# A change to a kernel

A Trainium2 kernel in raw Bass. Each change is traced through the code before it is run; then its result is given, and at the end why.

## The inputs

From the reference program:

~~~python
kernel_name = 'mk_vit_tower_cls_d1_tok_img256_r4_778c12'
~~~

The reference program's inputs, by name, type and shape:

~~~text
x: float32 [32, 1, 224, 224]
cls_tok: float32 [1, 1, 64]
L0_tok_W: float32 [64, 49]
L0_tok_b: float32 [64]
L0_tok_pos: float32 [1, 1024, 64]
L0_attn_dt: float32 [64, 16]
L0_attn_B_w: float32 [16, 64]
L0_attn_C_w: float32 [64, 16]
L0_attn_conv_w: float32 [64, 1, 4]
L0_attn_conv_b: float32 [64]
L0_attn_in_w: float32 [128, 64]
L0_attn_in_b: float32 [128]
L0_attn_out_w: float32 [64, 64]
L0_attn_out_b: float32 [64]
L0_attn_gamma: float32 [64]
L0_attn_beta: float32 [64]
L0_ffn_ln1_w: float32 [64]
L0_ffn_ln2_w: float32 [64]
L0_ffn_wq: float32 [64, 64]
L0_ffn_wk: float32 [32, 64]
L0_ffn_wv: float32 [32, 64]
L0_ffn_wo: float32 [64, 64]
L0_ffn_router_w: float32 [8, 64]
L0_ffn_w1: float32 [8, 170, 64]
L0_ffn_w2: float32 [8, 64, 170]
L0_ffn_w3: float32 [8, 170, 64]
~~~

## The kernel

This version passes the check below. Parts that the changes do not touch are left out, as marked.

~~~python
from contextlib import ExitStack
import concourse.bass as bass
from concourse import mybir
F32 = mybir.dt.float32
BF16 = mybir.dt.bfloat16
F16 = mybir.dt.float16
ALU = mybir.AluOpType
ACT = mybir.ActivationFunctionType
AX_X = mybir.AxisListType.X
P = 128
D = 64
IMG, PATCH = 224, 7
GRID = IMG // PATCH
PIX = PATCH * PATCH
L = GRID * GRID
T = L + 1
TP = T + 1
THIRD = TP // 3
STATE = 16
TAPS = 4
NH, NKV, HD = 4, 2, 16
# ... lines 22 to 30 left out
    kind, e = UNITS[i]
    return e if kind == "e" else NE + e
def unit_rows(i):
    kind, e = UNITS[i]
# ... lines 35 to 43 left out
C_IDENT = 0
C_MEAN = C_IDENT + P
# ... lines 46 to 57 left out
def shape_constants():
# ... lines 59 to 62 left out
    c[:, C_IDENT:C_IDENT + P] = eye
# ... lines 64 to 70 left out
    c[:, C_MASK_K:C_MASK_K + P] = np.where(later.T, MASKED, 0)
# ... lines 72 to 79 left out
    cos, sin = np.cos(freqs).T, np.sin(freqs).T
# ... lines 81 to 95 left out
EARLY, EARLY_END = columns(("vec", 32), ("tok_w", P), ("mean", P), ("pos", TP), ("in_r", P), ("in_p", P),
                           ("dt_w", P), ("b_w", P), ("c_w", P), ("out_w", P))
# ... lines 98 to 100 left out
def lay_out(a):
# ... lines 102 to 112 left out
    laid = {"patches": np.ascontiguousarray(x.reshape(images // 2, 2 * PIX, L))}
# ... lines 114 to 116 left out
    single = {"tok_b": a["L0_tok_b"], "in_b_p": a["L0_attn_in_b"][:D], "in_b_r": a["L0_attn_in_b"][D:],
              "conv_b": a["L0_attn_conv_b"], "out_b": a["L0_attn_out_b"], "gamma": a["L0_attn_gamma"],
              "beta": a["L0_attn_beta"], "ln1": a["L0_ffn_ln1_w"], "ln2": a["L0_ffn_ln2_w"]}
    single.update({f"tap{t}": a["L0_attn_conv_w"][:, 0, t] for t in range(TAPS)})
# ... lines 121 to 126 left out
    put(early, "tok_w", both(a["L0_tok_W"].T))
    put(early, "in_p", both(a["L0_attn_in_w"][:D].T))
    put(early, "in_r", both(a["L0_attn_in_w"][D:].T))
    put(early, "out_w", both(a["L0_attn_out_w"].T))
    for j in range(4):
        put(early, "dt_w", both(a["L0_attn_dt"]), 0, 2 * STATE * j)
        put(early, "b_w", both(a["L0_attn_B_w"].T), 0, 2 * STATE * j)
        put(early, "c_w", both(a["L0_attn_C_w"].T), 2 * STATE * j)
    for b in range(2):
        put(early, "pos", a["cls_tok"].reshape(D, 1), D * b)
        put(early, "pos", a["L0_tok_pos"][0].T, D * b, 1)
# ... lines 138 to 140 left out
    put(late, "qk_w", qk.T)
    put(late, "qk_swapped", qk[swap].T)
    put(late, "v_w", a["L0_ffn_wv"].T)
    for h in range(NH):
        put(late, "o_w", a["L0_ffn_wo"][:, HD * h:HD * (h + 1)].T, 32 * h)
    put(late, "router", both(a["L0_ffn_router_w"].T))
    w2 = a["L0_ffn_w2"]
    for q, places in enumerate(DOWN_LEFT):
        for b, (j, e) in enumerate(places):
            put(late, "w2", w2[2 * q + b, :, :FULL].T, 0, q * P + D * b)
            put(late, "w2", w2[e, :, FULL:].T, LEFT * j, (PAIRS + q) * P + D * b)
    for name in ("w1", "w3"):
        w, raw = a["L0_ffn_" + name], np.zeros((P, SLOTS * P), np.float32)
        for u in range(2):
            for e in range(NE):
                raw[D * u:D * (u + 1), e * P:(e + 1) * P] = w[e, :FULL].T
            for i, experts in enumerate(LEFTOVERS):
                for j, e in enumerate(experts):
                    at = (NE + i) * P + LEFT * j
                    raw[D * u:D * (u + 1), at:at + LEFT] = w[e, FULL:].T
# ... lines 161 to 164 left out
VEC = ["tok_b", "in_b_p", "in_b_r", "conv_b", "out_b", "gamma", "beta", "ln1", "ln2",
       "tap0", "tap1", "tap2", "tap3", "ln_eps", "rms_eps", "bn_a", "bn_b", "eps_product"]
class Chip:
    def __init__(self, nc, ctx, images):
# ... lines 169 to 179 left out
        self.out_w = self.part("early", "out_w")
# ... lines 181 to 195 left out
        self.stats = sb("stats", (images // 2) * 3 * 6)
# ... lines 197 to 204 left out
    def const(self, at, n=P):
        return self.consts[:, at:at + n]
    def v(self, name):
        i = VEC.index(name)
        return self.vec[:, i:i + 1]
QUAD = 4
XP_RING, H_RING, GATE_RING_M, CONV_RING, O_RING, PATCH_RING = 2, 3, 8, 7, 3, 4
FIRST_AT = {-2: range(1, 4), -1: range(4, 8), 0: range(8, 15), 1: range(15, 20), 2: range(20, 27)}
def mix_order(pairs):
    order = []
    for s in range(-2, pairs + QUAD + 1):
        g, r = divmod(s - QUAD - 1, QUAD)
        back = r if 0 <= g < pairs // QUAD else None
        p = QUAD * g
        step = [("embed", s + 2), ("mean", s + 1), ("scale", s)]
        step += {0: [("decay", g)], 2: [("c", p + 2), ("out", p), ("out", p + 1), ("gated", p + 2), ("gated", p + 3),
                     ("take_out", p), ("take_out", p + 1)],
                 3: [("out", p + 2), ("out", p + 3), ("take_out", p + 2), ("take_out", p + 3)]}.get(back, [])
# ... lines 223 to 229 stand in the diff
    return order
FIRST_PRODUCTS = (1, 4, 8, 10, 15, 17, 20, 22)
def mix_slots(pairs):
    products = []
    for kind, x in mix_order(pairs):
        if kind in ("embed", "mean", "res", "xp", "var", "decay", "out"):
            products.append((kind, x))
        elif kind == "scan":
            products.append(("b", x))
        elif kind == "c":
            products += [("c", x), ("c", x + 1)]
        elif kind == "first" and x in FIRST_PRODUCTS:
            products.append((kind, x))
# ... lines 243 to 245 left out
def mix(nc, chip, dram, images):
# ... lines 247 to 250 left out
    with ExitStack() as ctx:
        def sem(name):
            return ctx.enter_context(nc.semaphore(name))
        def ring(name, n, cols=L):
            return [ctx.enter_context(nc.sbuf_tensor(f"{name}{k}", [P, cols], F32)) for k in range(n)]
        patches, h, xc, sq = ring("patches", PATCH_RING), ring("h", H_RING, TP), ring("xc", H_RING), ring("sq", 2)
        xp, gate, xconv = ring("xp", XP_RING, T + TAPS - 1), ring("gate", GATE_RING_M), ring("xconv", CONV_RING)
        o = ring("o", O_RING, TP)
        decay, scan, = ring("decay", 1)[0], ring("scan", 1)[0]
        states = ring("states", 1, T)[0]
        single = ring("single", 1, 16)[0]
        one, f_xc, f_sq, f_gate, f_xp, f_conv, f_decay, f_y, f_o, f_h = (single[:, i:i + 1] for i in range(10))
        ones = bass.AP(single, 0, [[16, P], [0, L]])
        early_loaded, late_loaded = sem("early_loaded"), sem("late_loaded")
        rest_loaded = sem("rest_loaded")
        patches_loaded = [sem(f"patches_loaded{k}") for k in range(PATCH_RING)]
        h_stored = [sem(f"h_stored{k}") for k in range(H_RING)]
# ... lines 268 to 274 stand in the diff
        N_PRESET = 1 + XP_RING + 2 * H_RING + O_RING
        def halves(ap):
            return ap.rearrange("p (c n) -> p c n", c=2)
        def product(key):
            return chip.psum[:, 2 * slot[key]:2 * slot[key] + 2, :]
        def one_column(n):
            return chip.bank[2 * slot["first", n]][:, 0:1]
        block = ctx.enter_context(nc.Block())
        @block.sync
        def _(sp):
            def load(p):
                sp.dma_start(patches[p % PATCH_RING][0:2 * PIX, :], dram["patches"][p])\
                  .then_inc(patches_loaded[p % PATCH_RING], 16)
            sp.dma_start(chip.early[:, 0:EARLY_FIRST], dram["early_weights"][:, 0:EARLY_FIRST]).then_inc(early_loaded, 16)
            load(0)
            sp.dma_start(chip.early[:, EARLY_FIRST:], dram["early_weights"][:, EARLY_FIRST:]).then_inc(rest_loaded, 16)
            for p in range(1, PATCH_RING):
                load(p)
            sp.dma_start(chip.late[:, :], dram["late_weights"]).then_inc(late_loaded, 16)
            sp.dma_start(chip.consts[:, :], dram["shape_consts"]).then_inc(late_loaded, 16)
            for kind, p in order:
                if kind == "embed":
                    sp.wait_ge(s["h_ready"], p + 1)
                    sp.dma_start(bass.AP(h_dram.tensor, p * (2 * D * TP), [[TP, P], [1, TP]]), h[p % H_RING][:, :])\
                      .then_inc(h_stored[p % H_RING], 16)
                    if p + PATCH_RING < pairs:
                        sp.wait_ge(s["embed_ready"], p + 1)
# ... lines 302 to 307 stand in the diff
                sp.wait_ge(h_stored[k], 16 * len(range(k, pairs, H_RING)))
            for k in range(O_RING):
                sp.wait_ge(o_stored[k], 16 * len(range(k, pairs, O_RING)))
            sp.wait_ge(late_loaded, 32)
        @block.gpsimd
        def _(pool):
            pool.memset(one, 1.0).then_inc(preset, 1)
            for k in range(XP_RING):
                pool.memset(xp[k][:, 0:TAPS - 1], 0.0).then_inc(preset, 1)
            for k in range(H_RING):
                pool.memset(h[k][:, T:TP], 0.0).then_inc(preset, 1)
            for k in range(O_RING):
                pool.memset(o[k][:, T:TP], 0.0).then_inc(preset, 1)
            pool.wait_ge(early_loaded, 16)
            for k in range(H_RING):
                pool.tensor_copy(h[k][:, 0:1], chip.pos[:, 0:1]).then_inc(preset, 1)
# ... lines 324 to 329 stand in the diff
                    if x >= 2:
                        act.wait_ge(s["u_ready"], x - 1)
                    act.activation(sq[x % 2][:, :], xc[x % H_RING][:, :], ACT.Square).then_inc(s["sq_ready"], 1)
                elif kind == "var":
                    act.wait_ge(s["var_ready"], x + 1)
                    act.activation(halves(sq[x % 2][:, :]), product(("var", x)), ACT.Ln, bias=chip.v("ln_eps"))\
                       .then_inc(s["log_ready"], 1)
                    act.wait_ge(s["log_ready"], x + 1)
                    act.activation(sq[x % 2][:, :], sq[x % 2][:, :], ACT.Exp, scale=-0.5).then_inc(s["rstd_ready"], 1)
                elif kind == "res":
                    act.wait_ge(s["res_ready"], x + 1)
                    if x >= GATE_RING_M:
                        act.wait_ge(s["out_ready"], x - GATE_RING_M + 1)
                    act.activation(halves(gate[x % GATE_RING_M][:, :]), product(("res", x)), ACT.Silu,
                                   bias=chip.v("in_b_r")).then_inc(s["gate_ready"], 1)
                elif kind == "xp":
                    act.wait_ge(s["xp_summed"], x + 1)
                    act.wait_ge(preset, N_PRESET)
                    if x >= XP_RING:
# ... lines 349 to 354 stand in the diff
                        act.wait_ge(s["carried_ready"], x)
                    act.activation(halves(decay[:, :]), product(("decay", x)), ACT.Exp).then_inc(s["decay_ready"], 1)
                elif kind == "first" and x in (3, 5, 6, 9, 11, 16):
                    act.wait_ge(first, x - 1)
                    if x == 3:
                        ins = act.activation(f_sq, f_xc, ACT.Square)
                    elif x == 5:
                        ins = act.activation(f_sq, one_column(4), ACT.Ln, bias=chip.v("ln_eps"))
                    elif x == 6:
                        ins = act.activation(f_sq, f_sq, ACT.Exp, scale=-0.5)
                    elif x == 9:
                        ins = act.activation(f_gate, one_column(8), ACT.Silu, bias=chip.v("in_b_r"))
                    elif x == 11:
                        ins = act.activation(f_xp, one_column(10), ACT.Identity, bias=chip.v("in_b_p"))
# ... lines 369 to 372 left out
        def _(dve):
            dve.wait_ge(early_loaded, 16)
            dve.tensor_scalar(chip.pos[:, 1:T], chip.pos[:, 1:T], chip.v("tok_b"), None, ALU.add).then_inc(posed, 1)
            dve.wait_ge(posed, 1)
            dve.wait_ge(preset, N_PRESET)
            for kind, x in order:
                if kind == "embed":
                    to = h[x % H_RING][:, 1:T]
                    dve.wait_ge(s["embed_ready"], x + 1)
                    if x >= H_RING:
                        dve.wait_ge(h_stored[x % H_RING], 16 * (x // H_RING))
                    dve.tensor_tensor(halves(to), product(("embed", x)), halves(chip.pos[:, 1:T]), ALU.add)\
                       .then_inc(s["h_ready"], 1)
                elif kind == "mean":
                    dve.wait_ge(s["mean_ready"], x + 1)
                    if x >= H_RING:
                        dve.wait_ge(s["xp_summed"], x - H_RING + 1)
                    dve.tensor_tensor(halves(xc[x % H_RING][:, :]), halves(h[x % H_RING][:, 1:T]),
                                      product(("mean", x)), ALU.subtract).then_inc(s["xc_ready"], 1)
                elif kind == "scale":
                    dve.wait_ge(s["rstd_ready"], x + 1)
                    dve.tensor_tensor(xc[x % H_RING][:, :], xc[x % H_RING][:, :], sq[x % 2][:, :], ALU.mult)\
# ... lines 395 to 406 stand in the diff
                elif kind == "scan":
                    dve.wait_ge(s["decay_ready"], x + 1)
                    dve.wait_ge(first, 18)
                    dve.tensor_tensor_scan(scan[:, :], decay[:, :], ones, f_decay, ALU.mult, ALU.mult)\
                       .then_inc(s["scan_ready"], 1)
                    dve.wait_ge(s["b_ready"], x + 1)
                    dve.wait_ge(s["scan_ready"], x + 1)
                    dve.tensor_tensor(halves(scan[:, :]), halves(scan[:, :]), product(("b", x)), ALU.mult)\
                       .then_inc(s["bx_ready"], 1)
                    dve.wait_ge(s["bx_ready"], x + 1)
                    dve.tensor_tensor_scan(states[:, 1:], ones, scan[:, :], states[:, 0:1], ALU.mult, ALU.add)\
                       .then_inc(s["states_ready"], 1)
                elif kind == "states":
                    dve.wait_ge(s["states_ready"], x + 1)
                    dve.tensor_tensor(scan[:, :], states[:, 0:L], decay[:, :], ALU.mult).then_inc(s["carried_ready"], 1)
                    dve.wait_ge(s["carried_ready"], x + 1)
                    dve.tensor_tensor(states[:, 1:], states[:, 1:], scan[:, :], ALU.subtract).then_inc(s["y_ready"], 1)
                elif kind == "gated":
                    dve.wait_ge(s["c_ready"], x + 1)
# ... lines 426 to 441 stand in the diff
                        ins = dve.bn_stats(chip.stats[:, at:at + 6], to[:, c * THIRD:min((c + 1) * THIRD, T)])
                    ins.then_inc(s["stats_ready"], 1)
                elif kind == "first" and x in (2, 7, 12, 13, 14, 18, 19, 21, 23, 24, 25, 26):
                    dve.wait_ge(first, x - 1)
                    if x == 2:
                        ins = dve.tensor_tensor(f_xc, chip.pos[:, 0:1], one_column(1), ALU.subtract)
                    elif x == 7:
                        ins = dve.tensor_tensor(f_xc, f_xc, f_sq, ALU.mult)
                    elif x == 12:
                        ins = dve.tensor_scalar(f_conv, f_xp, chip.v("tap3"), chip.v("conv_b"), ALU.mult, ALU.add)
                    elif x in (13, 14):
                        ins = dve.tensor_copy(xp[x - 13][:, TAPS - 1:TAPS], f_xp)
                    elif x == 18:
                        ins = dve.tensor_tensor(states[:, 0:1], one_column(17), f_decay, ALU.mult)
                    elif x == 19:
                        ins = dve.tensor_copy(f_y, one_column(17))
                    elif x == 21:
                        ins = dve.tensor_tensor(f_gate, f_gate, one_column(20), ALU.mult)
                    elif x == 23:
                        ins = dve.scalar_tensor_tensor(f_o, one_column(22), chip.v("out_b"), f_conv, ALU.add, ALU.add)
# ... lines 462 to 465 left out
        def _(pe):
            read_by = {"embed": "h_ready", "mean": "xc_ready", "var": "log_ready", "res": "gate_ready",
                       "xp": "xp_ready", "decay": "decay_ready", "b": "bx_ready", "c": "g_ready", "out": "o_ready"}
# ... lines 469 to 476 left out
            def whole(key, w, x):
                to = product(key)
                for c in range(2):
                    ins = pe.matmul(to[:, c, :], w, x[:, c * 512:(c + 1) * 512], start=True, stop=True)
                return ins
            def by_columns(key, w, g):
                to = product(key)
                for c in range(2):
                    for j in range(QUAD):
                        rows = slice(32 * j, 32 * (j + 1))
                        x = xconv[(QUAD * g + j) % CONV_RING]
# ... lines 488 to 491 left out
            for kind, x in order:
                if kind == "embed":
                    pe.wait_ge(patches_loaded[x % PATCH_RING], 16 * (x // PATCH_RING + 1))
                    slot_free((kind, x))
                    whole((kind, x), chip.tok_w[0:2 * PIX], patches[x % PATCH_RING][0:2 * PIX, :])\
                        .then_inc(s["embed_ready"], 1)
                elif kind == "mean":
                    pe.wait_ge(s["h_ready"], x + 1)
                    slot_free((kind, x))
                    whole((kind, x), chip.mean, h[x % H_RING][:, 1:T]).then_inc(s["mean_ready"], 1)
                elif kind == "var":
                    pe.wait_ge(s["sq_ready"], x + 1)
                    slot_free((kind, x))
                    whole((kind, x), chip.mean, sq[x % 2][:, :]).then_inc(s["var_ready"], 1)
                elif kind == "res":
# ... lines 507 to 509 left out
                    whole((kind, x), chip.in_r, xc[x % H_RING][:, :]).then_inc(s["res_ready"], 1)
                elif kind == "xp":
                    pe.wait_ge(s["u_ready"], x + 1)
                    slot_free((kind, x))
                    whole((kind, x), chip.in_p, xc[x % H_RING][:, :]).then_inc(s["xp_summed"], 1)
                elif kind == "decay":
                    pe.wait_ge(s["xconv_ready"], QUAD * (x + 1))
                    slot_free((kind, x))
                    by_columns((kind, x), chip.dt_w, x).then_inc(s["dt_ready"], 1)
                elif kind == "scan":
                    pe.wait_ge(s["xconv_ready"], QUAD * (x + 1))
                    slot_free(("b", x))
                    by_columns(("b", x), chip.b_w, x).then_inc(s["b_ready"], 1)
                elif kind == "c":
                    pe.wait_ge(s["y_ready"], x // QUAD + 1)
                    slot_free(("c", x))
                    slot_free(("c", x + 1))
                    for c in range(2):
                        for p in (x, x + 1):
                            rows = slice(32 * (p % QUAD), 32 * (p % QUAD + 1))
                            ins = pe.matmul(product(("c", p))[:, c, :], chip.c_w[rows],
                                            states[rows, 1 + c * 512:1 + (c + 1) * 512], start=True, stop=True)
                            if c == 1:
                                ins.then_inc(s["c_ready"], 1)
# ... lines 534 to 540 stand in the diff
                              20: (chip.c_w[0:2 * STATE], f_y[0:2 * STATE]), 22: (chip.out_w, f_gate)}[x]
                    pe.wait_ge(first, x - 1)
                    if x >= 8:
                        pe.wait_ge(rest_loaded, 16)
                    slot_free((kind, x))
                    pe.matmul(one_column(x), w, got, start=True, stop=True).then_inc(first, 1)
HI, MID, LO = range(3)
Q_TERMS = (HI, HI, MID, HI, LO, MID)
K_TERMS = (HI, MID, HI, LO, HI, MID)
TERMS = len(Q_TERMS)
SPLIT = TERMS * HD
BIASED = SPLIT + 3
M_COLS = TILES * NH + 1
def max_items():
    items = []
    for tile in range(TILES):
        keys = P * (tile + 1)
        for part, first, n in ((0, 0, min(keys, 512)), (1, 512, keys - 512)):
            if n > 0:
                heads = {P: 4, 2 * P: 2}.get(n, 1)
# ... lines 561 to 571 left out
    tile, _, heads, first, n, _ = MAX_ITEMS[q]
# ... lines 573 to 576 left out
    groups, first = [], 0
# ... lines 578 to 584 left out
def attention_tasks(images):
# ... lines 586 to 588 left out
    def back(kind, m, x, per, n):
        at = m * per + x - n
        return (kind, *divmod(at, per)) if at >= 0 else None
    def earlier(kind, m, n, x=0):
# ... lines 593 to 600 left out
    for q in range(images // 2):
# ... lines 602 to 604 left out
        task("pool", ("add", q, 0), 2.4, at, ("affine", q, 0))
        task("sp", ("store_h2", q, 0), 1.2, at + 0.5, ("add", q, 0), lands=5.0)
        for c in range(3):
            task("pe", ("mean", q, c), 0.62, at + 0.1 + c / 10, ("add", q, 0), ("center", q, c - 1) if c else None)
# ... lines 609 to 619 left out
    for m in range(images):
# ... lines 621 to 623 left out
        for c in range(6):
            task("pe", ("turn", m, c), 0.62, m - 2.75 + c / 9, ("load_hn", m, 0), back("turned", m, c, 6, 1))
            task("dve", ("turned", m, c), 0.43, m - 2.75 + c / 9, ("turn", m, c), back("turned", m, c, 6, 1),
                 earlier("split", m, 1, 1) if c == 0 else None)
        for step in range(5):
            task("pool", ("split", m, step), 2.3, m - 1.9 + step / 10,
                 ("split", m, step - 1) if step else ("turned", m, 5), earlier("split", m, 1, 4), earlier("layout", m, 1))
# ... lines 631 to 633 left out
        for q in range(N_MAX):
# ... lines 635 to 639 left out
            task("pe", ("max", m, q), 0.03 + cols * 0.00042 + 0.06 * masks, order, ("layout", m, 0),
                 back("take", m, q, N_MAX, 2), back("max", m, q, N_MAX, 1))
            task("dve", ("take", m, q), 0.08 + cols * 0.00104, order, ("max", m, q), back("take", m, q, N_MAX, 1))
# ... lines 643 to 647 left out
        for t in range(N_SETS):
            c, j, _, n = SETS[t]
            masked = 2 if P * j >= Q_CHUNKS[c][0] and j < TILES else 0
            for half in range(2):
                x = 2 * t + half
                task("pe", ("score", m, x), 0.02 + 2 * max(n * 0.00042, 0.06) , m + x / (2 * N_SETS),
                     ("place", m, 0) if x == 0 else None, back("exp", m, x, 2 * N_SETS, 2),
                     back("score", m, x, 2 * N_SETS, 1))
                ring = m * N_SETS + t - RING // 2
                freed = ("values", ring // N_SETS, group_of[ring % N_SETS]) if ring >= 0 else None
                task("act", ("exp", m, x), 0.15 + 2 * n * 0.00078, m + x / (2 * N_SETS), ("score", m, x), freed,
                     ("prepare", 0, 5) if m == x == 0 else None,
                     back("exp", m, x, 2 * N_SETS, 1))
                if masked:
                    task("pool", ("clear", m, x), 0.5, m + x / (2 * N_SETS) - 0.5, ("exp", m, x))
        for g, sets in enumerate(VALUE_GROUPS):
# ... lines 664 to 666 left out
            task("pe", ("values", m, g), cost, m + (sets[-1] + 2.5) / N_SETS, ("exp", m, 2 * sets[-1] + 1),
                 *[("clear", m, 2 * t + half) for t in sets if t in DIAGONAL_SETS for half in range(2)],
                 ("take_v", m, 0), back("gather", m, c, 3, 1) if first_of_chunk else None,
                 ("prepare", 0, 3) if m == g == 0 else None,
                 back("values", m, g, n_groups, 1))
        for c in range(3):
            w = Q_CHUNKS[c][1] - Q_CHUNKS[c][0]
            at = m + (LAST_SET[c] + 2.5) / N_SETS
            task("act", ("gather", m, c), 0.1 + w * 0.00083, at - 0.2, ("values", m, group_of[LAST_SET[c]]),
                 back("norm", m, c, 3, 1))
            task("dve", ("norm", m, c), 0.4 + w * 0.0042, at, ("gather", m, c), back("output", m, c, 3, 1))
            task("pe", ("output", m, c), 0.05 + w * 0.00175, at, ("norm", m, c), back("output", m, c, 3, 1))
# ... lines 679 to 684 left out
def attention_plan(images):
# ... lines 686 to 700 left out
    while left:
# ... lines 702 to 722 left out
        for user in users.get(key, ()):
# ... lines 724 to 729 left out
def attend(nc, chip, dram, images):
# ... lines 731 to 736 left out
    with ExitStack() as ctx:
# ... lines 738 to 757 left out
        largest, smallest, scale, peak, diag = (sb(x, n) for x, n in (
            ("largest", 2), ("smallest", 2), ("scale", 2), ("peak", 1), ("diag", 2)))
# ... lines 760 to 769 left out
        MAX_BANKS, SCORE_BANKS, SUM_BANK, SHARED_BANK = (0, 1), (2, 4), 6, 7
# ... lines 771 to 795 left out
        NSPLIT, NSHIFT, SHIFT_DMAS, SPLIT_DMAS, N_CLEARED = 5, 5, 2 * 16, 2 * TERMS * 16, 12
# ... lines 797 to 799 left out
        def _(sp):
# ... lines 801 to 808 left out
            def store_h2(q):
# ... lines 810 to 813 left out
                sp.dma_start(bass.AP(dram["h2"].tensor, images * D * TP + q, [[TP, P], [1, 1]]),
                             pair_h[:, L:T], allow_slow_non_contiguous=True).then_inc(h2_stored, 16)
# ... lines 816 to 848 left out
            def place_shift(m):
# ... lines 850 to 855 left out
                sp.dma_start(split[m % 3][rows, 0:NH, 0:L], bass.AP(tensor, at, [[M_COLS * P, 3], [L, NH], [1, L]]))\
                  .then_inc(shift_placed[m % 3], 16)
                sp.dma_start(split[m % 3][rows, 0:NH, L:TP],
                             bass.AP(tensor, at + NH * L + 30, [[M_COLS * P, 3], [32, NH], [1, 2]]))\
                  .then_inc(shift_placed[m % 3], 16)
            def store_x2(m):
# ... lines 862 to 864 left out
                sp.dma_start(bass.AP(dram["x2"].tensor, (images + m % 2) * D * TP + m // 2, [[TP, D], [1, 1]]),
                             x2[0:D, L:T], allow_slow_non_contiguous=True).then_inc(x2_stored, 16)
# ... lines 867 to 886 left out
        def _(pool):
# ... lines 888 to 902 left out
            def split_shift(m):
                step = m * NSHIFT
# ... lines 905 to 911 left out
                pool.wait_ge(shift_steps, START + step + 2)
                pool.tensor_tensor(shift_rest[:, :], shift_down[:, :], sp3[:, HI, :], ALU.subtract).then_inc(shift_steps, 1)
                pool.tensor_tensor(sp3[:, MID, :], shift_down[:, :], sp3[:, HI, :], ALU.subtract).then_inc(shift_steps, 1)
                pool.wait_ge(shift_steps, START + step + 4)
                pool.tensor_tensor(sp3[:, LO, :], shift_rest[:, :], sp3[:, MID, :], ALU.subtract).then_inc(shift_steps, 1)
            nothing = pool.to_reg(0.0)
            for kind, m, x in plan["pool"]:
# ... lines 919 to 922 left out
                elif kind == "add":
                    pool.wait_ge(affined, START + m + 1)
                    pool.tensor_tensor(pair_h[:, :], pair_h[:, :], pair_xc[:, :], ALU.add).then_inc(added, 1)
                elif kind == "apply":
                    pool.wait_ge(rooted, START + 2 * m + x + 1)
                    to = (pair_z, pair_hn)[x]
                    pool.tensor_tensor(to[:, :], pair_xc[:, :], to[:, :], ALU.mult).then_inc(applied, 1)
                elif x == 0:
                    pool.wait_ge(shared_read, START + use_of["turn", m, 5])
                    pool.tensor_tensor(qk[0:QK, :], by_cos[0:QK, :], by_sin[0:QK, :], ALU.add).then_inc(split_steps, 1)
                elif x == 1:
                    pool.wait_ge(parts_stored, START + 16 * m)
                    pool.tensor_tensor(p3[:, HI, :], by_cos[0:QK, :], by_sin[0:QK, :], ALU.add).then_inc(split_steps, 1)
# ... lines 936 to 944 left out
        def _(act):
# ... lines 946 to 953 left out
            act.activation(var[:, :], var[:, :], ACT.Exp, scale=-0.5).then_inc(batch_power, 1)
            def affine(q):
# ... lines 956 to 958 left out
                act.activation(pair_xc[:, :], pair_xc[:, :], ACT.Identity, scale=chip.v("bn_a"),
                               bias=chip.v("bn_b")).then_inc(affined, 1)
# ... lines 961 to 963 left out
            def logs(q):
# ... lines 965 to 971 left out
                act.activation(pair_z[:, :], pair_var[:, :], ACT.Ln, bias=chip.v("ln_eps"))
                act.activation(pair_hn[:, :], pair_var[:, :], ACT.Ln, scale=1.0 + RMS_EPS, bias=chip.v("eps_product"))\
                   .then_inc(logged, 1)
            def root(q, x):
                act.wait_ge(logged, START + q + 1)
                to = (pair_z, pair_hn)[x]
                act.activation(to[:, :], to[:, :], ACT.Exp, scale=-0.5).then_inc(rooted, 1)
            def exponentials(m, x):
# ... lines 980 to 988 left out
                act.activation(pr[(2 * at + half) % RING][0:keys, :, 0:n], psum[0:keys, b:b + 2, 0:n], ACT.Exp,
                               scale=HD ** -0.5).then_inc(exps, 1)
            def take_v(m):
# ... lines 992 to 996 left out
                got = shared[:, 0:9 * NKV * HD].rearrange("p (t g c) -> p t g c", t=9, g=NKV)
                act.activation(v[m % 2][:, 0:8, :, 0:HD].rearrange("p t g c -> p (t g) c"),
                               got[:, 0:8].rearrange("p t g c -> p (t g) c"), ACT.Copy)
                act.activation(v[m % 2][0:1, 8, :, 0:HD], got[0:1, 8], ACT.Copy).then_inc(shared_read, 1)
# ... lines 1001 to 1029 left out
        def _(dve):
            dve.bn_aggr(own[:, :], chip.stats[:, :].rearrange("p (n s) -> p n s", s=6)).then_inc(batch, 1)
            for w, by in ((chip.qk_w, "ln1"), (chip.qk_swapped, "ln1"), (chip.v_w, "ln1"), (chip.router, "ln2")):
                dve.tensor_scalar(w, w, chip.v(by), None, ALU.mult).then_inc(prepared, 1)
# ... lines 1034 to 1038 left out
            dve.scalar_tensor_tensor(spread[:, :], spread[:, :], spread[:, 0:1], own[:, 1:2], ALU.mult, ALU.add)\
               .then_inc(batch, 1)
            for to, at in ((chip.ident16, C_IDENT), (chip.mask_q16, C_MASK_Q)):
                dve.tensor_copy(to[:, :], chip.const(at)).then_inc(prepared, 1)
            dve.wait_ge(batch_summed, START + 2)
            dve.tensor_scalar(var[:, :], bank[SUM_BANK][:, 0:1], BN_EPS, None, ALU.add).then_inc(batch, 1)
            dve.tensor_copy(chip.spread16[:, :], chip.const(C_SPREAD, 2 * PAIRS * P)).then_inc(prepared, 1)
            dve.wait_ge(batch_power, START + 2)
            dve.tensor_tensor(chip.v("bn_a"), var[:, :], chip.v("gamma"), ALU.mult).then_inc(batch, 1)
            dve.wait_ge(batch, START + 6)
            dve.tensor_tensor(both[:, :], both[:, :], chip.v("bn_a"), ALU.mult).then_inc(batch, 1)
# ... lines 1050 to 1054 left out
            dve.tensor_copy(causal[:, 512 - P:512], chip.const(C_MASK_Q)).then_inc(cleared, 1)
            def prepare(x):
                if x < 2:
# ... lines 1058 to 1060 left out
                    dve.tensor_scalar(w, w, chip.v("ln2"), None, ALU.mult).then_inc(prepared, 1)
# ... lines 1062 to 1064 left out
                    if x == 1:
                        dve.wait_ge(prepared, START + 11)
                        dve.scalar_tensor_tensor(largest[:, :], smallest[:, :], -1.0, largest[:, :], ALU.mult, ALU.max)\
                           .then_inc(prepared, 1)
                elif x == 2:
# ... lines 1070 to 1072 left out
                    dve.tensor_scalar(diag[0:2, :], chip.const(C_IDENT)[0:2, 0:2], peak[0:2, :], None, ALU.mult)\
                       .then_inc(prepared, 1)
                elif x == 3:
# ... lines 1076 to 1079 left out
                    dve.reciprocal(scale[:, :], largest[:, :]).then_inc(prepared, 1)
                    dve.tensor_scalar(chip.unscale[:, :], largest[:, :], 1.0 / (W_TOP * X_SCALE), None, ALU.mult)\
                       .then_inc(prepared, 1)
                    dve.wait_ge(prepared, START + 16)
                    dve.tensor_scalar(scale[:, :], scale[:, :], W_TOP, None, ALU.mult).then_inc(prepared, 1)
                else:
                    k = x - 4
                    to, half, by = (chip.w1, chip.w3)[k], SLOTS * P, scale[:, k:k + 1]
                    dve.wait_ge(prepared, START + 18)
                    dve.tensor_scalar(to[:, 0:half], rows_of[k], by, None, ALU.mult).then_inc(prepared, 1)
                    dve.wait_ge(prepared, START + 19 + 2 * k)
                    dve.scalar_tensor_tensor(to[:, half:], rows_of[k], by, to[:, 0:half], ALU.mult, ALU.subtract)\
# ... lines 1092 to 1100 left out
            def take_turn(m, c):
# ... lines 1102 to 1107 left out
                dve.tensor_tensor(to[0:QK, cols], shared[0:QK, 0:THIRD], chip.const(table, TP)[0:QK, cols], ALU.mult)\
                   .then_inc(shared_read, 1)
            def take_max(m, q):
                tile, h, heads, _, n, part = MAX_ITEMS[q]
                at = m * N_MAX + q
                got = bank[MAX_BANKS[at % 2]]
# ... lines 1114 to 1119 left out
                if diagonal_alone(q):
                    dve.tensor_tensor_reduce(allowed[at % 2][:, 0:n], got[:, 0:n], causal[:, 512 - n:512], 1.0, -3e38,
                                             ALU.add, ALU.max, mx[:, part, col:col + 1]).then_inc(max_taken, 1)
                elif tile < TILES:
                    dve.tensor_reduce(mx[:, part, col:col + (heads - 1) * TILES + 1:TILES],
                                      got[:, 0:heads * n].rearrange("p (h n) -> p h n", h=heads), AX_X, ALU.max)\
                       .then_inc(max_taken, 1)
                else:
                    dve.tensor_reduce(mx[:, part, M_COLS - 1:M_COLS], got[:, 0:n], AX_X, ALU.max).then_inc(max_taken, 1)
# ... lines 1129 to 1133 left out
            def normalize_chunk(m, c):
# ... lines 1135 to 1142 left out
                dve.tensor_tensor(cells, cells, ratio.unsqueeze(2).to_broadcast([P, w // 32, 32]), ALU.mult)\
# ... lines 1144 to 1148 left out
            def add_residual(m, c):
# ... lines 1150 to 1154 left out
                dve.tensor_tensor(x2[0:D, lo:hi], z[m % 2][0:D, lo:hi], shared[0:D, 0:hi - lo], ALU.add)\
# ... lines 1156 to 1174 left out
        def _(pe):
            pe.wait_ge(batch, START + 1)
            pe.matmul(summed[:, 0:2], chip.const(C_HALF), own[:, :], start=True, stop=True).then_inc(batch_summed, 1)
            pe.wait_ge(batch, START + 4)
            pe.matmul(summed[:, 0:1], chip.const(C_HALF), spread[:, :], start=True, stop=True).then_inc(batch_summed, 1)
            def find_peak(x):
                if x == 0:
                    pe.wait_ge(batch, START + 5)
                    pe.wait_ge(prepared, START + 12)
                    pe.transpose(summed[0:2, 0:P], largest[:, :], chip.const(C_IDENT)).then_inc(peaks, 1)
# ... lines 1185 to 1188 left out
            def average(kind, q, c):
# ... lines 1190 to 1194 left out
                pe.matmul(shared[:, 0:THIRD], chip.const(C_MEAN), x[:, c * THIRD:(c + 1) * THIRD],
# ... lines 1196 to 1297 left out
BLOCK = 512
# ... lines 1299 to 1302 left out
GATE_RING = 4
AHEAD_STEPS = 6
N_TILES = L // P
# ... lines 1306 to 1347 left out
def route_and_mix_experts(nc, chip, dram, images):
# ... lines 1349 to 1354 left out
    with ExitStack() as ctx:
# ... lines 1356 to 1363 left out
        base = [sb(f"base{k}", L) for k in range(2)]
        flat = sb("flat", L)
        high, low = sb("high", L, F16), sb("low", L, F16)
        halves = [[sb(f"halves{k}{b}", L, F16) for b in range(2)] for k in range(2)]
        turned = [sb(f"turned{k}", L, BF16) for k in range(2)]
        squares, rms = sb("squares", L), sb("rms", L)
        gate = [sb(f"gate{r}", BLOCK) for r in range(GATE_RING)]
# ... lines 1371 to 1374 left out
        whole = sb("whole", L)
# ... lines 1376 to 1398 left out
        def use(n, step):
            return n * len(E_SHARED) + (len(E_PROLOGUE_SHARED) + E_SHARED.index(step) + 1)
        def use_first(step):
            return E_PROLOGUE_SHARED.index(step) + 1
# ... lines 1403 to 1415 left out
        def _(sp):
# ... lines 1417 to 1419 left out
            def emit(n, c):
                sp.wait_ge(closes, START + n * 2 + c + 1)
                sp.dma_start(bass.AP(dram["out"].tensor, n * (2 * D * T) + c * BLOCK, [[T, P], [1, BLOCK]]),
                             cut(whole, c)).then_inc(stored[c], 16)
            def move(slot):
                for b in range(2):
                    for part, source in enumerate((high, low)):
                        sp.dma_start(halves[slot][b][D * part:D * (part + 1), :], source[D * b:D * (b + 1), :])\
# ... lines 1428 to 1441 left out
            sp.dma_start(bass.AP(dram["out"].tensor, L, [[T, P], [2 * D * T, TAIL], [1, 1]]),
                         whole[:, 0:TAIL], allow_slow_non_contiguous=True).then_inc(tail_stored, 16)
# ... lines 1444 to 1449 left out
        def _(pool):
            pool.memset(wparts[:, :], 0.0).then_inc(cleared, 1)
            pool.wait_ge(loaded[0], START + 32)
            pool.tensor_tensor(base[0][:, :], x2[0][:, 0:L], h2[0][:, 0:L], ALU.add).then_inc(based, 1)
            for i in range(turns):
                for k in range(2):
                    n = 2 * i + k
                    for f in range(BLOCKS):
                        pool.wait_ge(folds, START + n * 2 + (f // 2 - 1))
                        for p in range(1, PAIRS):
# ... lines 1460 to 1462 left out
                            pool.tensor_tensor(added[f][:, :], (weighed[0] if p == 1 else added[f])[:, :],
                                               weighed[p][:, :], ALU.add).then_inc(adds, 1)
                        if f == 0:
# ... lines 1466 to 1468 left out
                            pool.tensor_tensor(base[s][:, :], x2[s][:, 0:L], h2[s][:, 0:L], ALU.add)\
                                .then_inc(based, 1)
        @block.scalar
        def _(act):
            act.wait_ge(cleared, START + 1)
            def prepare(kind, n, slot, times, at):
                if kind == "square":
                    act.wait_ge(loaded[slot], START + times * 32)
                    act.activation(squares[:, :], x2[slot][:, 0:L], ACT.Square).then_inc(squared, 1)
                elif kind == "norm":
                    act.wait_ge(shared_read, START + at)
                    act.activation(rms[:, :], rms[:, :], ACT.Ln, bias=chip.v("rms_eps")).then_inc(rms_ready, 1)
                    act.wait_ge(rms_ready, START + n * 2 + 1)
                    act.activation(rms[:, :], rms[:, :], ACT.Exp, scale=-0.5).then_inc(rms_ready, 1)
# ... lines 1483 to 1489 left out
            def take_gate(n, y):
# ... lines 1491 to 1493 left out
                act.activation(gate[y % GATE_RING][0:held, :], bank[A_BANKS[y % 2]][0:held, :], ACT.Silu,
                               scale=chip.unscale[0:held, 0:1]).then_inc(gates, 1)
# ... lines 1496 to 1522 left out
            act.activation(gate[0][:, 0:N_UNITS * TW], bank[A_BANKS[0]][:, 0:N_UNITS * TW], ACT.Silu,
                           scale=chip.unscale[:, 0:1]).then_inc(tail_gate, 1)
# ... lines 1525 to 1527 left out
        def _(dve):
            dve.wait_ge(cleared, START + 1)
            first_weight = groups(chip.const(C_FIRST, GR * NE))
# ... lines 1531 to 1534 left out
            def choose(pair, x, at):
# ... lines 1536 to 1549 left out
                if x == 1:
                    dve.wait_ge(exp_ready, START + pair + 1)
                    then(dve.tensor_reduce(per_group[:, :], pb, AX_X, ALU.add))
                    then(dve.reciprocal(per_group[:, :], per_group[:, :]), 2)
                elif x == 2:
                    then(dve.tensor_tensor(pb, pb, to_all(per_group), ALU.mult))
                    then(dve.tensor_reduce(best[:, :], pb, AX_X, ALU.max), 2)
                elif x == 3:
                    then(dve.tensor_tensor(oh, pb, to_all(best), ALU.is_equal))
                    then(dve.tensor_tensor(oh, oh, first_weight, ALU.mult), 2)
# ... lines 1560 to 1562 left out
                elif x == 5:
                    then(dve.scalar_tensor_tensor(second[:, :], one_hot[:, :], -2.0, prob[:, :], ALU.mult, ALU.add))
                    then(dve.tensor_reduce(best2[:, :], sc, AX_X, ALU.max), 2)
                elif x == 6:
                    then(dve.tensor_tensor(ot, sc, to_all(best2), ALU.is_equal))
                    then(dve.tensor_tensor(ot, ot, first_weight, ALU.mult), 2)
# ... lines 1569 to 1571 left out
                elif x == 8:
                    then(dve.tensor_tensor(oh, oh, ot, ALU.add))
                    then(dve.tensor_tensor(pb, pb, oh, ALU.mult), 2)
                elif x == 9:
                    then(dve.scalar_tensor_tensor(per_group[:, :], best[:, :], 1e-9, best2[:, :], ALU.add, ALU.add))
                    then(dve.reciprocal(per_group[:, :], per_group[:, :]), 2)
                elif x == 10:
                    then(dve.tensor_tensor(pb, pb, to_all(per_group), ALU.mult))
# ... lines 1580 to 1586 left out
            def prepare(kind, x, pair, slot, at):
# ... lines 1588 to 1592 left out
                elif kind == "flat":
                    dve.wait_ge(rms_ready, START + pair * 2 + 2)
                    dve.tensor_tensor(flat[:, :], x2[slot][:, 0:L], rms[:, :], ALU.mult).then_inc(flat_ready, 1)
                elif x == 0:
                    dve.wait_ge(moved, START + pair * 64)
                    dve.scalar_tensor_tensor(high[:, :], x2[slot][:, 0:L], X_SCALE, rms[:, :], ALU.mult, ALU.mult)\
                       .then_inc(flat_ready, 1)
                else:
                    dve.wait_ge(flat_ready, START + pair * 3 + 2)
                    dve.scalar_tensor_tensor(low[:, :], flat[:, :], X_SCALE, high[:, :], ALU.mult, ALU.subtract)\
                       .then_inc(flat_ready, 1)
            def hide(n, y):
# ... lines 1605 to 1609 left out
                dve.scalar_tensor_tensor(hidden[i][0:held, :], bank[B_BANKS[y % 2]][0:held, :],
                                         chip.unscale[0:held, 1:2], gate[y % GATE_RING][0:held, :],
                                         ALU.mult, ALU.mult).then_inc(hiddens, 1)
            def weigh(n, g, at):
# ... lines 1614 to 1617 left out
                dve.tensor_tensor(weighed[p][:, :], bank[OUT_BANKS[g % 2]], spread[g % 2][:, :], ALU.mult)\
# ... lines 1619 to 1628 left out
            for i in range(turns):
                for k in range(2):
                    n = 2 * i + k
                    for kind, x in E_ORDER:
# ... lines 1633 to 1636 left out
                        elif kind == "close":
# ... lines 1638 to 1640 left out
                            dve.tensor_tensor(cut(whole, x), cut(base[k], x), total[:, :], ALU.add)\
# ... lines 1642 to 1648 left out
            dve.scalar_tensor_tensor(hidden[0][:, 0:N_UNITS * TW], bank[B_BANKS[0]][:, 0:N_UNITS * TW],
                                     chip.unscale[:, 1:2], gate[0][:, 0:N_UNITS * TW], ALU.mult, ALU.mult)\
# ... lines 1651 to 1653 left out
            dve.tensor_tensor(weighed[0][:, 0:PAIRS * TW], bank[OUT_BANKS[0]][:, 0:PAIRS * TW],
                              spread[0][:, 0:PAIRS * TW], ALU.mult).then_inc(tail_weighed, 1)
            dve.wait_ge(tail_weighed, START + 1)
            dve.tensor_reduce(added[0][:, 0:TW], weighed[0][:, 0:PAIRS * TW].rearrange("p (g n) -> p n g", g=PAIRS),
                              AX_X, ALU.add).then_inc(tail_weighed, 1)
# ... lines 1659 to 1661 left out
            dve.tensor_tensor(whole[:, 0:TAIL], base[pairs % 2][:, 0:TAIL], total[:, 0:TAIL], ALU.add)\
               .then_inc(tail_closed, 1)
        @block.tensor
        def _(pe):
            pe.wait_ge(cleared, START + 1)
            def step(kind, x, slot, at, pair):
# ... lines 1668 to 1691 left out
            def up(kind, n, y, slot):
# ... lines 1693 to 1703 left out
                for part in range(2):
                    at = (part * SLOTS + unit_slot(i)) * P
                    ins = pe.matmul(to[0:held, :], weights[:, at:at + held], cut(halves[slot][b], c),
# ... lines 1707 to 1750 left out
            for kind, x in E_PROLOGUE:
                if kind in ("mean", "route", "turn_weights"):
                    step(kind, x, 0, use_first((kind, x)), 0)
# ... lines 1754 to 1759 left out
            for i in range(turns):
                for k in range(2):
                    n = 2 * i + k
                    for kind, x in E_ORDER:
# ... lines 1764 to 1769 left out
                        elif kind == "fold":
                            pe.wait_ge(adds, START + n * (ADDS * BLOCKS) + ADDS * 2 * (x + 1))
                            pe.wait_ge(closes, START + n * 2 + x)
                            for b in range(2):
                                ins = pe.matmul(total[D * b:D * (b + 1), :], chip.const(C_FOLD, D),
                                                added[2 * x + b][:, :], start=True, stop=True)
                            ins.then_inc(folds, 1)
                        elif kind in ("mean", "route", "turn_weights"):
                            step(kind, x, (k + 1) % 2, use(n, (kind, x)), n + 1)
# ... lines 1779 to 1781 left out
            for banks, weights in ((A_BANKS, chip.w1), (B_BANKS, chip.w3)):
                for i in range(N_UNITS):
                    held = unit_rows(i)
                    for b in range(2):
                        first = i * TW + b * TAIL
                        for part in range(2):
                            at = (part * SLOTS + unit_slot(i)) * P
                            ins = pe.matmul(bank[banks[0]][0:held, first:first + TAIL], weights[:, at:at + held],
                                            halves[pairs % 2][b][:, 0:TAIL], start=part == 0, stop=part == 1)
# ... lines 1791 to 1818 left out
            for b in range(2):
                ins = pe.matmul(total[D * b:D * (b + 1), 0:TAIL], chip.const(C_FOLD, D),
# ... lines 1821 to 1827 left out
        chip = Chip(nc, ctx, images)
# ... lines 1829 to 1831 left out
def kernel(**inputs):
# ... lines 1833 to 1840 left out
    dram["out"] = nc.dram_tensor("out", (images // 2, 2, D, T), F32, kind="ExternalOutput").ap()
    build(nc, dram)
    result = run_bass_kernel_spmd(nc, [arrays], core_ids=[0])
    return np.asarray(result.results[0]["out"]).transpose(0, 1, 3, 2).reshape(images, T, D)
~~~

## The check

Each version is built for the chip and then run in the instruction-level simulator with its race detector on. The run must end, and the outputs must be finite and agree with the reference within bounds. A version can fail by a data race, a semaphore race, a deadlock, NaN or inf, wrong values, a read of memory that it has not written, or a refusal by the build. The simulator fills memory that was never written with NaN and refuses most reads of bytes that still belong to an earlier tile.

## Change 1, to the kernel above

~~~diff
--- before.py
+++ after.py
@@ -223,7 +223,8 @@
         step += [("res", s), ("xp", s), ("var", s + 1)]
         step += [("states", g)] if back == 1 else []
         step.append(("conv", s - 1))
-        step += {0: [("scan", g)], 1: [("c", p), ("gated", p), ("gated", p + 1)]}.get(back, [])
+        step += {0: [("scan", g)], 1: [("c", p), ("gated", p), ("gated", p + 1)],
+                 2: [("stats", p), ("stats", p + 1)], 3: [("stats", p + 2), ("stats", p + 3)]}.get(back, [])
         by_group = ("decay", "scan", "states")
         order += [(kind, x) for kind, x in step if 0 <= x < (pairs // QUAD if kind in by_group else pairs)]
         order += [("first", n) for n in FIRST_AT.get(s, ())]
@@ -268,7 +269,7 @@
         o_stored = [sem(f"o_stored{k}") for k in range(O_RING)]
         preset, posed, first = sem("preset"), sem("posed"), sem("first")
         names = """embed_ready h_ready mean_ready xc_ready sq_ready var_ready log_ready rstd_ready u_ready
-            res_ready gate_ready xp_summed xp_ready conv_steps xconv_ready dt_ready decay_ready b_ready
+            res_ready gate_ready xp_summed xp_ready first_tap conv_steps xconv_ready dt_ready decay_ready b_ready
             scan_ready bx_ready states_ready carried_ready y_ready c_ready g_ready out_ready o_ready
             stats_ready""".split()
         s = {name: sem(name) for name in names}
@@ -302,6 +303,7 @@
                         load(p + PATCH_RING)
                 elif kind == "take_out":
                     sp.wait_ge(s["o_ready"], p + 1)
+                    sp.wait_ge(first, 26)
                     sp.dma_start(bass.AP(o_dram.tensor, p * (2 * D * TP), [[TP, P], [1, TP]]), o[p % O_RING][:, :])\
                       .then_inc(o_stored[p % O_RING], 16)
             for k in range(H_RING):
@@ -324,6 +326,12 @@
         @block.scalar
         def _(act):
             act.wait_ge(early_loaded, 16)
+            def start_conv(x):
+                act.wait_ge(s["xp_ready"], x + 1)
+                if x >= CONV_RING:
+                    act.wait_ge(s["out_ready"], x - CONV_RING + 1)
+                act.activation(xconv[x % CONV_RING][:, :], xp[x % XP_RING][:, 1:1 + L], ACT.Identity,
+                               bias=chip.v("conv_b"), scale=chip.v("tap0")).then_inc(s["first_tap"], 1)
             for kind, x in order:
                 if kind == "mean":
                     act.wait_ge(s["xc_ready"], x + 1)
@@ -349,6 +357,19 @@
                         act.wait_ge(s["xconv_ready"], x - XP_RING + 1)
                     act.activation(halves(xp[x % XP_RING][:, TAPS:]), product(("xp", x)), ACT.Identity,
                                    bias=chip.v("in_b_p")).then_inc(s["xp_ready"], 1)
+                    if x > 0:
+                        start_conv(x)
+                elif kind == "conv" and x == 0:
+                    act.wait_ge(first, 14)
+                    start_conv(x)
+                elif kind == "take_out":
+                    to = o[x % O_RING]
+                    act.wait_ge(s["out_ready"], x + 1)
+                    if x >= O_RING:
+                        act.wait_ge(s["stats_ready"], x - O_RING + 1)
+                        act.wait_ge(o_stored[x % O_RING], 16 * (x // O_RING))
+                    act.activation(halves(to[:, 1:T]), product(("out", x)), ACT.Identity, bias=chip.v("out_b"))\
+                       .then_inc(s["o_ready"], 1)
                 elif kind == "decay":
                     act.wait_ge(s["dt_ready"], x + 1)
                     if x >= 1:
@@ -395,12 +416,10 @@
                        .then_inc(s["u_ready"], 1)
                 elif kind == "conv":
                     to, got = xconv[x % CONV_RING], xp[x % XP_RING]
-                    dve.wait_ge(s["xp_ready"], x + 1)
-                    dve.wait_ge(first, 14)
-                    dve.tensor_scalar(to[:, :], got[:, 1:1 + L], chip.v("tap0"), chip.v("conv_b"), ALU.mult, ALU.add)\
-                       .then_inc(s["conv_steps"], 1)
+                    dve.wait_ge(s["first_tap"], x + 1)
                     for t in range(1, TAPS):
-                        dve.wait_ge(s["conv_steps"], x * (TAPS - 1) + t)
+                        if t > 1:
+                            dve.wait_ge(s["conv_steps"], x * (TAPS - 2) + t - 1)
                         dve.scalar_tensor_tensor(to[:, :], got[:, t + 1:t + 1 + L], chip.v(f"tap{t}"), to[:, :],
                                                  ALU.mult, ALU.add)\
                            .then_inc(s["conv_steps" if t < TAPS - 1 else "xconv_ready"], 1)
@@ -426,16 +445,9 @@
                     dve.wait_ge(s["gate_ready"], x + 1)
                     g = gate[x % GATE_RING_M][:, :]
                     dve.tensor_tensor(halves(g), product(("c", x)), halves(g), ALU.mult).then_inc(s["g_ready"], 1)
-                elif kind == "take_out":
+                elif kind == "stats":
                     to = o[x % O_RING]
-                    dve.wait_ge(s["out_ready"], x + 1)
-                    dve.wait_ge(s["xconv_ready"], x + 1)
                     dve.wait_ge(first, 26)
-                    if x >= O_RING:
-                        dve.wait_ge(o_stored[x % O_RING], 16 * (x // O_RING))
-                    dve.scalar_tensor_tensor(halves(to[:, 1:T]), product(("out", x)), chip.v("out_b"),
-                                             halves(xconv[x % CONV_RING][:, :]), ALU.add, ALU.add)\
-                       .then_inc(s["o_ready"], 1)
                     dve.wait_ge(s["o_ready"], x + 1)
                     for c in range(3):
                         at = x * 18 + 6 * c
@@ -534,7 +546,13 @@
                 elif kind == "out":
                     pe.wait_ge(s["g_ready"], x + 1)
                     slot_free((kind, x))
-                    whole((kind, x), chip.out_w, gate[x % GATE_RING_M][:, :]).then_inc(s["out_ready"], 1)
+                    pe.wait_ge(late_loaded, 32)
+                    to = product((kind, x))
+                    for w, got, n in ((chip.const(C_IDENT), xconv[x % CONV_RING], 0),
+                                      (chip.out_w, gate[x % GATE_RING_M], 1)):
+                        for c in range(2):
+                            ins = pe.matmul(to[:, c, :], w, got[:, c * 512:(c + 1) * 512], start=n == 0, stop=n == 1)
+                    ins.then_inc(s["out_ready"], 1)
                 elif kind == "first" and x in FIRST_PRODUCTS:
                     w, got = {1: (chip.mean, chip.pos[:, 0:1]), 4: (chip.mean, f_sq), 8: (chip.in_r, f_xc),
                               10: (chip.in_p, f_xc), 15: (chip.dt_w, f_conv), 17: (chip.b_w, f_conv),
~~~

### Trace

1. Hunks in diff order.
 - `mix_order`: adds `("stats", ...)` at back 2 and 3, after conv in each step.
 - Names: adds semaphore `first_tap`.
 - SP `take_out`: waits `first` 26 before storing `o[p % 3]`.
 - ACT: defines `start_conv(x)`, which reads `xp[x % 2]`, writes `xconv[x % 7]` and increments `first_tap`.
 - ACT branches: after `xp` when `x > 0`; at `conv` when `x == 0`; `take_out` reads product `out`, writes `o`, increments `o_ready`.
 - DVE `conv`: tap 0 removed, waits on `first_tap`; `conv_steps` is now 2 per x.
 - DVE `take_out` becomes `stats`, and its add of xconv is gone.
 - PE `out`: an identity matmul on xconv, then `out_w` on gate, into the two banks of one slot.

2. Stats placement. Back 2 is s = p+7: `take_out` p and p+1, later `stats` p and p+1. Back 3 is s = p+8: `take_out` p+2 and p+3, then their `stats`. Can the ring of 3 lock? For p = 0, `take_out(3)` on ACT waits `stats_ready` 1, given by `stats(0)` one step earlier. `take_out(4)` at s = 11 waits `stats_ready` 2, given at s = 7. It also waits `o_stored[1]` 16, from the store of o(1). No cycle appears.

3. Column 0 of `o`. The lines for first 24 to 26 are partly left out. `dve.wait_ge(first, 26)` stays before `bn_stats`, and SP now has its own wait. The store reads all of `o` only after both waits. The increment on the last `bn_stats` covers the three on the FIFO Vector queue, and it guards the ACT rewrite of `o`.

4. PE `out`. Per bank c, the identity matmul has start true and stop false; then `out_w` has start false and stop true. The order is bank 0, bank 1, bank 0, bank 1. Does one start clear the other partial sum? The Trainium skill's PSUM page says `first_mm` clears only the bank containing the output, and c = 0 and c = 1 are separate banks of 512 fp32. Both partial sums survive. The identity comes from `consts`, loaded under `late_loaded`, and `pe.wait_ge(late_loaded, 32)` requires both DMAs in full. SP issues them without waiting on PE, so no deadlock. The result is xconv + out_w·gate, and ACT adds `out_b`: the same sum as before.

5. Who orders xconv before PE `out`? PE waited `xconv_ready >= QUAD * (g + 1)` for the decay and b products of that group, earlier on its queue. Reuse: `start_conv(x)` waits `out_ready` x-6. For x = 7 that is 1: `out(0)` at s = 7 stands before `xp(7)`. For x = 8 it is 2, also `out(1)` at s = 7. For x = 9 it is 3, `out(2)` at s = 8. For x = 10, `out(3)` is also at s = 8. No cycle: `gated(0)` and `gated(1)` stand at s = 6.

6. `conv_steps`. For t = 2 the wait is 2x+1, for t = 3 it is 2x+2; taps 1 and 2 increment it and tap 3 increments `xconv_ready`. For x = 0: waits 1 and 2. For x = 5: waits 11 and 12 after 10 from earlier. The counts agree.

7. `xp` ring. `xp(x)` on ACT waits `xconv_ready` x-1, so `xp[x % 2]` is rewritten only after conv(x-2) finishes all taps. `start_conv(x)` waits `xp_ready` x+1 on its own engine, which closes the same-engine read after write. Column 3 of `xp[1]` is written by first 14 on DVE. Does `start_conv(1)` miss it, having no wait on `first`? The product xp(1) needs `u_ready` 2 from DVE `scale(1)`, which queues after first 14 at the end of step 0. On a strict FIFO Vector queue that orders it.

8. Order of `start_conv` calls. A step holds `("res", s), ("xp", s), ("var", s + 1)` and then `("conv", s - 1)`. In step 0, `xp(0)` runs with x = 0, so `if x > 0` skips the call, and conv(-1) is filtered out. In step 1, ACT meets `xp(1)` and calls `start_conv(1)`: it writes `xconv[1]` and raises `first_tap` to 1. Then come the Ln and Exp of `var(2)`. Only then comes `("conv", 0)`, with `start_conv(0)` writing `xconv[0]` and raising `first_tap` to 2. In step 2, `start_conv(2)` gives 3. The calls run 1, 0, 2, 3.

9. What does DVE conv(0) wait for? `dve.wait_ge(s["first_tap"], x + 1)` is `first_tap >= 1`, which is met by `start_conv(1)`. The next instruction is tap 1 of x = 0: it reads and writes `to = xconv[0]`. Does another wait bring in `start_conv(0)`? The removed block held the `xp_ready` and `first` 14 waits; neither would cover it anyway. The t = 2 wait concerns DVE only. Nothing orders DVE tap 1 on `xconv[0]` with the ACT write of `xconv[0]`.

10. Timing. Between the two ACT calls stand Ln and Exp over 1024 columns, each about 1 µs by the skill's ScalarE formula, plus a semaphore wait between them. DVE's queue in step 1, up to conv(0), is embed(3), mean(2), scale(1), conv(0), and scale(1) is already done because xp(1) depends on it. DVE therefore starts on `xconv[0]` as soon as `first_tap` is 1, reading bytes nobody has written. The ACT write lands later, among the DVE taps. For x = 1 the wait for 2 covers both calls, and from x = 2 the counts line up again.

11. Is it a semaphore race? All `first_tap` increments come from ACT in a fixed order, so the value 1 has a single source. The fault is the unordered pair on `xconv[0]`.

12. Weighing. Rings, PSUM groups, counts and stores close. The swapped calls 1 and 0 leave DVE's first tap of pair 0 unordered with ACT's write to `xconv[0]`, on every schedule. The same read also takes unwritten bytes, so NaN or an unwritten-memory report is the rival label. With the race detector on, a data race on `xconv[0]` is the expected first report.

Verdict before the run: it fails with a data race (chance of passing: 4 in 100).

### Result

The version read memory that it had not written, or went out of bounds.

~~~text
RuntimeError: Attempt to read data for sbuf tensor xconv0 (id: 38) accessed memory that's uninitialized
~~~

## Trying a fix

Steps 8 to 10 found it: `xconv0` in the message is `xconv[0]`, read by DVE's tap 1 once `start_conv(1)` raised `first_tap` to 1. The repair must call `start_conv(0)` before `xp(1)`; after `first` 14, in step 0, is enough.

~~~diff
--- before.py
+++ after.py
@@ -360,7 +360,7 @@
                     if x > 0:
                         start_conv(x)
-                elif kind == "conv" and x == 0:
+                elif kind == "first" and x == 14:
                     act.wait_ge(first, 14)
-                    start_conv(x)
+                    start_conv(0)
                 elif kind == "take_out":
                     to = o[x % O_RING]
~~~

The ACT calls now run 0, 1, 2, so `first_tap >= x + 1` counts pair x's own write. The new risk is a lock at `first` 14 before step 1, but ACT's parts 9 and 11 and DVE's 12 to 14 all stand earlier in step 0. Later faults could still have been hidden, in the `out` groups or the `o` ring; their printed waits and counts close. Chance of passing: 86 in 100.

The patched version passed the check.

The run confirms that pair 0's tap 0, called before pair 1's, removes the unwritten read; the patched version was not run on a chip. The patch cures the fault and keeps tap 0 on ACT. Calling `start_conv(0)` inside the `xp` branch at x = 1, ahead of `start_conv(1)`, would give the same order. So the try was too strict in saying that the repair must call `start_conv(0)` before `xp(1)`. Its argument against a lock also needs PE's parts 8 and 10, which stand in step 0 too, and it rests on left-out lines for `slot_free` and for the increments of `first` on ACT and DVE; the run ended, so no lock occurred in it.

## Why change 1 failed

The rule comes from the code: a counting wait tells how many tap-0 writes have finished, not which pair's. The kernel before change 1 was protected because DVE wrote tap 0 itself and then waited on `conv_steps`.

A chip could be harmed too (not run). The Trainium skill's overview says engines run in parallel and synchronise only through semaphores, so DVE could accumulate onto stale bytes and ACT's late write could erase finished taps.

The trace in hindsight. Steps 8 to 10 reached the real cause; the wrong step is 12, which chose the label. It says "a data race on `xconv[0]` is the expected first report" and demotes the unwritten read to a rival.

Step 10 had already given the likely time order: DVE starts while ACT still has Ln, a `log_ready` wait and Exp ahead of `start_conv(0)`. Nothing earlier writes `xconv[0]`, as this is the ring's first use. The stated check refuses a read of unwritten memory, and on that order the read comes before ACT's write to the same tile. Step 12 assumed without checking that the race detector would speak before that refusal.

The unordered pair of step 9 is real in the code, though no message reports it. It is the same fault, and the patched version does not have it. The counts of step 8 hold on a recount.

To carry over. When one step of a chain moves to another engine behind a counting semaphore, list the increments in the producer's real queue order and check that the first x + 1 of them include item x's wherever the consumer of item x waits for x + 1. If the early consumer reads a buffer on its first use, the unwritten read may be reported rather than the race.
